# A change to a kernel

A Trainium2 kernel in raw Bass. Each change is traced through the code before it is run; then its result is given, and at the end why.

## The inputs

From the reference program:

~~~python
kernel_name = 'mk_prb_d1_jaxref_r2_9d93a5'
~~~

The reference program's inputs, by name, type and shape:

~~~text
L0_attn_x: float32 [2, 4096, 512]
L0_attn_A_ssm: float32 [512, 16]
L0_attn_B_ssm: float32 [512, 16]
L0_attn_C_ssm: float32 [512, 16]
L0_attn_D_ssm: float32 [512]
L0_attn_scale1: float32 [512]
L0_attn_scale2: float32 [512]
L0_attn_w1: float32 [512, 2048]
L0_attn_b1: float32 [2048]
L0_attn_w2: float32 [2048, 512]
L0_attn_b2: float32 [512]
L0_ffn_w_gate: float32 [1408, 512]
L0_ffn_w_up: float32 [1408, 512]
L0_ffn_w_down: float32 [512, 1408]
~~~

## The kernel

This version passes the check below. Parts that the changes do not touch are left out, as marked.

~~~python
from contextlib import ExitStack
import concourse.bass as bass
from concourse import mybir
ALU = mybir.AluOpType
ACT = mybir.ActivationFunctionType
F32 = mybir.dt.float32
F32R = mybir.dt.float32r
I32 = mybir.dt.int32
AX = mybir.AxisListType.X
P = 128
TOK = 8192
NT = TOK // P
D = 512
KD = D // P
FI = 1408
# ... lines 16 to 18 left out
NF = FI // P
LAG = 3
NP = NT // 2
NW = NP // 2 * NF + LAG
NV = 32
NB = NT // 4
SW = 1
K0 = 11
UW0 = 66
S0 = 99
# ... lines 29 to 36 left out
def first(n):
    return NF * (n // 2) + LAG * (n % 2)
def last(n):
# ... lines 40 to 52 stand in the diff
    JOBS.append(("h", _s - 1))
    if _s in SIDE:
        JOBS.append(SIDE[_s])
JOF = {job: m for m, job in enumerate(JOBS)}
# ... lines 57 to 71 stand in the diff
        return (4, 6)[m % 2]
    return 4 if m < MSSM and JOBS[m][0] == "h" else None
BEFORE = [max((q for q in range(m) if magnitude_bank(q) == magnitude_bank(m)), default=None) for m in range(len(JOBS))]
PLAN = [("bn", t) for t in range(NT)] + [("uw", t) for t in range(NT)]
LOADAT = {p: n for n, p in enumerate(PLAN)}
LATER = PLAN[4:]
ROOTS = [(0, 4), (4, 8), (8, 12), (12, 16)] + [(t, t + 8) for t in range(16, NT, 8)]
def rooted(t):
    return [lo <= t < hi for lo, hi in ROOTS].index(True) + 1
def plan_slice(s):
    def upto(s):
        if s < UW0:
# ... lines 84 to 90 stand in the diff
    b, f = n // 16, n % 16
    if b:
        return [(4 * (b + 1) + (f - 2) // 3, (f - 2) % 3)] if 2 <= f < 14 else []
    steps = [(4 + (f - 5) // 3, 2)] if f in (5, 8, 11, 14) else []
    if 2 <= f < 14 and (f - 2) % 3 < 2:
        steps.append((4 + (f - 2) // 3, (f - 2) % 3))
    return steps
def job_width(m):
    kind, i = JOBS[m]
    if kind == "h":
        return 2 * P * len(pairs(i))
    return CW[(i - 22) // 4] if kind == "w" and i >= 22 else 512
def build(nc, x, A, B, C, Dv, sc1, sc2, w1, b1, w2, b2, wg, wu, wd, cst, out):
    xt = x.rearrange("b (c t) d -> (b c) t d", t=P)
    ot = out.rearrange("b (c t) d -> (b c) t d", t=P)
    r_U = nc.dram_tensor("r_U", [32, P, NT, 16], F32, kind="Internal").ap()
    r_Y = nc.dram_tensor("r_Y", [16, P, P * 16], F32, kind="Internal").ap()
    r_Z = nc.dram_tensor("r_Z", [NT, P, D], F32, kind="Internal").ap()
# ... lines 109 to 114 stand in the diff
            return c.enter_context(nc.sbuf_tensor(name, shape, dt))
        def sem(name):
            return ctx.enter_context(nc.semaphore(name))
        def sems(name, n):
            return [sem(f"{name}{i}") for i in range(n)]
        bank = [ctx.enter_context(nc.psum_tensor(f"bank{i}", [P, 512], F32)) for i in range(8)]
        GB, UB_, DNB, SSB = bank[0], bank[1], [bank[i] for i in (2, 3, 5, 6)], [bank[4], bank[7]]
        VB = bank[7]
# ... lines 123 to 128 left out
        a128 = sbt(ctx, "a128", [P, 2 * NV])
        actx = ExitStack()
        Wd = [sbt(actx, f"Wd{h}", [P, 11, D], F32R) for h in range(2)]
        Wg, Wu = [], []
# ... lines 133 to 139 stand in the diff
        qs = sbt(actx, "qs", [P, 4, 2, 32])
        HT = [sbt(actx, f"HT{h}", [P, 2, 512], F32R) for h in range(2)]
        sg = sbt(actx, "sg", [P, 512])
        st6 = sbt(actx, "st6", [P, 2, 6])
        pctx = ExitStack()
        px = sbt(pctx, "px", [P, 4, D])
        kctx = ExitStack()
# ... lines 147 to 158 left out
        sctx = ExitStack()
# ... lines 160 to 179 left out
        xl1 = sbt(mctx, "xl1", [P, D])
        yl1 = sbt(mctx, "yl1", [P, D])
        for f in (8, 9, 10, 0, 1, 2, 3, 4, 5, 6, 7):
            piece(f)
        G2 = [sbt(mctx, f"G2{h}", [P, 2, D], F32R) for h in range(2)]
        gf = sbt(mctx, "gf", [P, 2, D])
        hT1 = [sbt(mctx, f"hT1{h}", [P, KD, D], F32R) for h in range(2)]
        zx1 = sbt(mctx, "zx1", [P, 4, D])
        sbt(mctx, "pad", [P, (base_ssm - nc.sbuf_base) // 4])
        hT0 = [sbt(mctx, f"hT0{h}", [P, KD, D], F32R) for h in range(2)]
        zx0 = sbt(mctx, "zx0", [P, 4, D])
        xl0 = sbt(mctx, "xl0", [P, D])
        yl0 = sbt(mctx, "yl0", [P, D])
        zl = sbt(mctx, "zl", [P, D])
        b2r = sbt(mctx, "b2r", [P, D])
        vec = sbt(mctx, "vec", [P, 20])
        rs2 = sbt(mctx, "rs2", [P, 2, 4])
        hT = [[hT0[h], hT1[h]] for h in range(2)]
        zx, xl, yl = [zx0, zx1], [xl0, xl1], [yl0, yl1]
        PB, ACC = [bank[7], bank[4]], bank[0:4]
# ... lines 200 to 205 stand in the diff
            sem("g"), sem("gu"), sem("sg"), sem("hm"), sem("t2"), sem("hh"), sem("hl"))
        s_dn, s_z = sem("dn"), sem("z")
        s_bn, s_ba, s_rs, s_rb, s_nb, s_uw = sem("bn"), sem("ba"), sem("rs"), sem("rb"), sem("nb"), sem("uw")
        s_kd, s_ka, s_kE, s_kC, s_kK = sem("kd"), sem("ka"), sem("kE"), sem("kC"), sem("kK")
        s_kR, s_kT, s_kV = sem("kR"), sem("kT"), sem("kV")
        s_uc, s_e, s_scan, s_sb, s_y, s_yo, s_sz = (
            sem("uc"), sem("e"), sem("scan"), sem("sb"), sem("y"), sem("yo"), sem("sz"))
        s_whi, s_wlo, s_xn, s_x1, s_sq, s_r2, s_hs0 = (
            sem("whi"), sem("wlo"), sem("xn"), sem("x1"), sem("sq"), sem("r2"), sem("hs0"))
        s_hs, s_hhi, s_hlo, s_zx0, s_zx1 = sem("hs"), sem("hhi"), sem("hlo"), sem("zx0"), sem("zx1")
        s_w1, s_gl, s_ghi, s_glo, s_w2, s_acc, s_o = (
            sem("w1"), sem("gl"), sem("ghi"), sem("glo"), sem("w2"), sem("acc"), sem("o"))
        d_cs, d_kin, d_xin, d_px = sem("d_cs"), sems("d_kin", 6), sems("d_xin", 4), sems("d_px", 4)
        d_rs, d_a128, d_rW, d_rK = sem("d_rs"), sem("d_a128"), sems("d_rW", 2), sem("d_rK")
        d_rV, d_uo = sem("d_rV"), sems("d_uo", 2)
# ... lines 221 to 226 stand in the diff
        def before(t):
            return t - 1 if 1 <= t <= 4 else t - 2 if t >= 6 else None
# ... lines 229 to 233 left out
        def w_src(i):
            if i < 22:
                return (wg, wu)[i % 2][i // 2 * P:(i // 2 + 1) * P, :]
            c, r = (i - 22) // 4, (i - 22) % 4
            return wd[r * P:(r + 1) * P, CO[c]:CO[c] + CW[c]]
        def job_dst(m):
            kind, i = JOBS[m]
# ... lines 241 to 246 stand in the diff
        def magnitudes(m):
# ... lines 248 to 268 stand in the diff
                kind, i = JOBS[m - 2]
                if kind == "h":
# ... lines 271 to 279 left out
        def sync_program(e):
            def load_w(m):
                if m >= NJ or HEAD[m][0] == "h":
                    return
                kind, i = HEAD[m]
                n = job_width(m)
                if m >= 4:
                    e.wait_ge(s_pa, m - 3)
                e.dma_start(xin[:, m % 4, 0:n], w_src(i) if kind == "w" else xt[i]).then_inc(d_xin[NLOAD[m] % 4], 16)
            def px_load(n):
                if n >= len(PLAN):
                    return
                if n >= 4:
                    kind, t = PLAN[n - 4]
                    e.wait_ge(s_bn if kind == "bn" else s_uw, t + 1)
                e.dma_start(px[:, n % 4], xt[PLAN[n][1]]).then_inc(d_px[n % 4], 16)
            def kernel_w_out(i):
                g, n = i // 4, 4 * (i % 4)
                e.wait_ge(s_kE, 4 * i + 4)
                e.dma_start(r_W[g * P:(g + 1) * P, n * P:(n + 4) * P].rearrange("p (n k) -> p n k", k=P),
                            kE[:, 4 * (i % 2):4 * (i % 2) + 4, 0:P]).then_inc(d_rW[i % 2], 16)
            def kernel_v_out(g):
                e.wait_ge(s_kV, 4 * g + 4)
                e.dma_start(r_V[:, g * P * NST:(g + 1) * P * NST], kV[:].rearrange("p d n -> p (d n)")
                            ).then_inc(d_rV, 16)
            def kernel_row(g):
                e.wait_ge(s_kR, g + 1)
                e.dma_start(r_K[g * P:(g + 1) * P], kR[:]).then_inc(d_rK, 16)
# ... lines 308 to 328 left out
            def v_load(v):
                for h in range(2):
# ... lines 331 to 335 left out
                    for i in range(2):
                        e.dma_start(sV[:, h, :, i], bass.AP(r_V.tensor, NST * (first_channel(v, h) + 16 * i),
                                                            [[D * NST, P], [NST, 4], [1, NST]])).then_inc(d_sV[h], 16)
            def tw_load(v):
# ... lines 340 to 343 left out
                for h in range(2):
                    for i in range(2):
                        e.dma_start(sT[:, h, i], bass.AP(r_K.tensor, 256 * (first_channel(v, h) + 16 * i),
                                                         [[1, P], [256, 4], [1, P]])).then_inc(d_sT[h], 16)
                    for q in range(4):
                        e.dma_start(sW[32 * q:32 * q + 32, h, q % 2],
                                    bass.AP(r_W.tensor, NST * P * (first_channel(v, h) + q),
# ... lines 351 to 359 stand in the diff
                else:
                    e.wait_ge(s_pa, NJ)
                e.dma_start(xin[:, 2 + t % 2], xt[t]).then_inc(d_xr[t % 2], 16)
            def z_out(t):
                e.wait_ge(s_z, t + 1)
                e.dma_start(r_Z[t], xin[:, 2 + t % 2]).then_inc(d_zo[t % 2], 16)
            def ssm_done():
                e.wait_ge(s_y, NV)
                e.wait_ge(s_yo, 2 * NV)
                e.wait_ge(d_sYo, 16 * 16)
                e.wait_ge(s_sb, 2 * NV)
                e.wait_ge(s_uc, 32)
                e.wait_ge(s_scan, 2 * NV)
            def vectors():
                ssm_done()
                e.dma_start(b2r[:], bass.AP(b2.tensor, 0, [[0, P], [1, D]])).then_inc(d_cv[0], 16)
# ... lines 376 to 379 left out
            def w_load(f):
                if f < 11:
                    e.wait_ge(s_gu, NW - 10 + f)
# ... lines 383 to 387 left out
            def pre_load(t):
# ... lines 389 to 395 left out
                e.dma_start(xl[k][:], xt[t]).then_inc(d_xl[t % 2], 16)
                if p is not None:
                    e.wait_ge(s_sq, p + 1)
                for i in range(2):
                    e.dma_start(yl[k][:].rearrange("p (g i k) -> p g i k", i=2, k=16)[:, :, i],
                                bass.AP(r_Y.tensor, (64 * i + t) * P * 16, [[16, P], [P * P * 16, 16], [1, 16]])
# ... lines 402 to 407 left out
            def prepare(t, part):
# ... lines 409 to 412 left out
                if part == 2:
                    if t < 4:
                        pre_load(t + 1)
                    elif t < NT - 2:
# ... lines 417 to 422 stand in the diff
                        z_out(2 * n + 1)
                    if s == (last(n - 1) + 4 if n else NF):
                        residual_load(2 * n)
                        residual_load(2 * n + 1)
                for n in plan_slice(s):
# ... lines 428 to 433 stand in the diff
                    e.wait_ge(s_ka, 3)
                    e.dma_start(r_s.rearrange("(g p n) -> p g n", p=P, n=NST), ks[:, A8]).then_inc(d_rs, 16)
                for i in range(16):
                    if s == TAPS[2 * i + 1] + 2:
                        kernel_w_out(i)
                    if i % 4 == 3 and s == TAPS[2 * i + 1] + 3:
                        kernel_row(i // 4)
                        kernel_v_out(i // 4)
                if s == S0 - 2:
                    u_load(0)
                    v_load(0)
                    tw_load(0)
                    u_load(1)
                if 0 <= k < 2 * NV:
                    v = k // 2
                    if k % 2 == 0 and v + 2 < NV:
                        u_load(v + 2)
                    if k % 2:
                        if v + 1 < NV:
                            v_load(v + 1)
                            tw_load(v + 1)
# ... lines 455 to 462 stand in the diff
            load_w(1)
            px_load(2)
# ... lines 465 to 467 left out
            for m in range(NJ):
                load_w(m + 3)
                if m == 20:
                    for n in range(4, 7):
                        px_load(n)
                    for n, par in enumerate((A, B, C)):
                        e.dma_start(kA[:, n], par.rearrange("(g p) n -> p g n", p=P)).then_inc(d_kin[n], 16)
                    e.dma_start(kv[:, 0], col(Dv), allow_slow_non_contiguous=True).then_inc(d_kin[3], 16)
# ... lines 476 to 481 stand in the diff
                    vectors()
                    pre_load(0)
# ... lines 484 to 493 left out
            for n in range(2, 16 * NB + 2):
# ... lines 495 to 506 left out
        def tensor_program(e):
            def turn(m):
                nk = job_width(m) // P
                for k in range(nk):
                    if k == 0:
                        e.wait_ge(s_ph, m + 1)
                        if TPOS[m] == 1:
                            e.wait_ge(d_cs, 16)
                        elif m < NJ and TPOS[m] >= 3:
# ... lines 516 to 528 stand in the diff
                        ins.then_inc(s_tr, 1)
            def minus_high(m):
                nk = job_width(m) // P
                e.wait_ge(s_hi, TPOS[m])
                if TPOS[m] == 1:
                    e.wait_ge(s_ni, 1)
                e.matmul(turned(m).rearrange("p (k c) -> p k c", c=P), nI[:], job_dst(m)[0], start=False, stop=True,
                         skip_group_check=True
                         ).then_inc(s_ng, 1)
            def gu_half(w, bi, part=range(KD)):
                f, n = w % NF, 2 * P * len(pairs(w))
                W, bk = ((Wg[f], GB), (Wu[f], UB_))[bi]
                for k in part:
# ... lines 542 to 550 stand in the diff
                                       start=(k == 0 and p_ == 0), stop=(k == KD - 1 and p_ == 2))
                        if k == KD - 1 and p_ == 2:
                            ins.then_inc((s_g, s_gu)[bi], 1)
            def down(w, part=None):
                f = w % NF
                tiles = [2 * n + j for n in pairs(w) for j in range(2)]
                for a, t in enumerate(tiles):
                    if part is not None and a != part:
                        continue
                    n = t // 2
                    for p_, (hh, wh) in enumerate(PASSES):
                        if a == 0 and p_ == 0:
                            e.wait_ge(s_hl, w + 1)
                            e.wait_ge(s_lo, max(TPOS[JOF["w", 22 + 4 * (f // 4) + r]] for r in range(4)))
                        if w == first(n) and n >= 2 and p_ == 0:
                            e.wait_ge(s_z, 2 * (n - 2) + t % 2 + 1)
                        if w == LAG and t % 4 == 2 and p_ == 0:
                            e.wait_ge(s_lo, NTH)
                            e.wait_ge(s_q, NJ)
                        ins = e.matmul(DNB[t % 4][:], HT[hh][:, w % 2, a * P:(a + 1) * P], Wd[wh][:, f, :],
                                       start=(w == first(n) and p_ == 0), stop=(w == last(n) and p_ == 2))
                        if a == len(tiles) - 1 and p_ == 2:
                            ins.then_inc(s_dn, 1)
            def kernel_turn(j):
                e.wait_ge(s_kC, j + 1)
                if j % 4 == 0 and j:
                    e.wait_ge(s_kV, j // 4)
                elif j == 0:
                    e.wait_ge(s_lo, NTH)
                e.matmul(VB[:, j % 4 * P:(j % 4 + 1) * P], kC[:, j % 4], ident, is_transpose=True, start=True, stop=True
                         ).then_inc(s_kT, 1)
            def ssm_states(v):
                e.wait_ge(s_uc, v + 1)
                if v:
# ... lines 585 to 591 stand in the diff
                    for q in range(4):
                        ins = e.matmul(SSB[0][32 * q:32 * q + 32, P * h:P * h + P],
                                       sV[:, h, q].rearrange("p i n -> p (i n)"), sUc[:, v % 2, :, 4 * h + q, :],
                                       start=True, stop=True, skip_group_check=True)
                    ins.then_inc(s_e, 1)
            def ssm_outputs(v):
                if v:
                    e.wait_ge(s_yo, 2 * v)
# ... lines 600 to 620 left out
                ins.then_inc(s_y, 1)
            def window(s):
                k = s - S0
# ... lines 624 to 630 stand in the diff
                if s >= NW:
                    mlp1(s - NW)
                if 2 <= s <= NW:
                    down(s - 2)
                if 0 <= k < 2 * NV and k % 2 == 0:
                    ssm_states(k // 2)
                j = tap_pair(s - 1)
                if j is not None:
                    kernel_turn(j)
                    kernel_turn(j + 1)
            def h_turn(t):
                X = xl[slot(t)]
                T = bank[7] if t < 4 else [bank[5], bank[6]][t % 2]
                e.wait_ge(s_hs0, t + 1)
                if t == 0:
                    e.wait_ge(s_yo, 2 * NV)
                elif t < 4:
                    e.wait_ge(s_hlo, t)
                elif t < 6:
# ... lines 650 to 656 left out
            def mlp1(n):
# ... lines 658 to 665 left out
                if n == 1:
                    e.wait_ge(s_yo, 2 * NV)
# ... lines 668 to 709 left out
        def vector_program(e):
# ... lines 711 to 737 left out
            def h_mult(w):
                n = job_width(JOF["h", w])
                e.wait_ge(s_sg, w + 1)
                e.wait_ge(s_gu, w + 1)
                e.tensor_tensor(sg[:, 0:n], UB_[:, 0:n], sg[:, 0:n], ALU.mult).then_inc(s_hm, 1)
            def h_rows(w):
                m = JOF["h", w]
                n = job_width(m)
                wait_qa(e, m)
                e.wait_ge(s_hm, w + 1)
                e.transpose(qa[:, m % 4, 0:n], sg[:, 0:n]).then_inc(s_src, 1)
            def h_back(w):
                m = JOF["h", w]
                n = job_width(m)
                e.wait_ge(s_ph, m + 1)
                e.transpose(qb[:, m % 2, 0:n], qa[:, m % 4, 0:n]).then_inc(s_t2, 1)
            def x_norm(m, slot_, wait):
                i = JOBS[m][1]
                wait()
                e.wait_ge(s_rb, rooted(i))
                wait_qa(e, m)
                e.tensor_scalar(qa[:, m % 4], xin[:, slot_], mv[:, i, 0:1], rst[:, i // 8, 0, i % 8:i % 8 + 1],
                                ALU.subtract, ALU.mult).then_inc(s_src, 1)
            def biggest(m):
                n = job_width(m)
                s_ = qs[:, m % 4, 0, 0:n // 16]
# ... lines 764 to 771 stand in the diff
                    e.wait_ge(s_ph, m - 3)
                e.tensor_reduce(s_, blk(job_in(m)), AX, ALU.max, apply_absolute_value=True).then_inc(s_mx, 1)
            def inverse(m):
                nb = job_width(m) // 16
                e.wait_ge(s_sc, m + 1)
                e.reciprocal(qs[:, m % 4, 1, 0:nb], qs[:, m % 4, 0, 0:nb]).then_inc(s_rc, 1)
            def front(m):
                s_ = qs[:, m % 4, 0, 0:job_width(m) // 16]
# ... lines 780 to 783 left out
            def mid_a(m):
                Aa, Bb = qa[:, m % 4, 0:job_width(m)], magnitudes(m)
                e.wait_ge(s_ab, m + 1)
                e.scalar_tensor_tensor(Aa, Bb, FLOOR, Aa, ALU.max, ALU.add).then_inc(s_t, 1)
            def mid_b(m):
                n = job_width(m)
                Aa, Bb = qa[:, m % 4, 0:n], magnitudes(m)
                e.wait_ge(s_t, m + 1)
                if magnitude_bank(m) is not None:
                    wait_qb(e, m)
                e.scalar_tensor_tensor(qb[:, m % 2, 0:n], Bb, FLOOR, Aa, ALU.max, ALU.subtract).then_inc(s_q, 1)
            def low(m):
                nk = job_width(m) // P
                hi, lo = job_dst(m)
# ... lines 798 to 803 stand in the diff
                if t >= 2:
                    e.wait_ge(s_ba, t - 1)
# ... lines 806 to 808 left out
            def batch_rsqrt(r):
                lo, hi = ROOTS[r]
                b, w = lo // 8, hi - lo
                v = rtmp[:, 0].rearrange("p (a c) -> p a c", a=2)[:, :, 0:w]
                t = rtmp[:, 1].rearrange("p (a c) -> p a c", a=2)[:, :, 0:w]
                var = mv[:, lo:hi, 1]
                def var_eps():
                    e.wait_ge(s_ba, hi)
# ... lines 817 to 872 left out
            def z_add(t):
                e.wait_ge(s_dn, last(t // 2) + 1)
                e.wait_ge(d_xr[t % 2], 16 * (t // 2 + 1))
                e.tensor_tensor(xin[:, 2 + t % 2], DNB[t % 4][:], xin[:, 2 + t % 2], ALU.add).then_inc(s_z, 1)
            todo = []
            def window(s):
                k = s - S0
                h, x_ = h_job(s), side(s)
# ... lines 881 to 888 stand in the diff
                    ssm_scan(k // 2, 0)
                for n in range(NP):
                    if s == last(n) + 3:
                        z_add(2 * n)
                        z_add(2 * n + 1)
                for n in plan_slice(s):
                    kind, t = LATER[n]
                    if kind == "bn":
# ... lines 897 to 905 stand in the diff
                    prepare((s - PRE0) // 3 - 1, 2)
                if outputs:
                    ssm_scan(k // 2, 1)
                if fronted is not None:
                    mid_a(fronted)
                    mid_b(fronted)
                mid_a(h)
                mid_b(h)
# ... lines 914 to 922 stand in the diff
                for r in range(2):
                    n = 2 * f + r
                    hi, lo = Wp[f][0][:, r], Wp[f][1][:, r]
                    e.wait_ge(s_whi, n + 1)
                    e.tensor_tensor(lo, Wr[f][:, r], hi.bitcast(F32), ALU.subtract).then_inc(s_wlo, 1)
            def tile_add(t):
                X, Y = xl[slot(t)][:], yl[slot(t)][:]
                e.wait_ge(d_xl[t % 2], 16 * (t // 2 + 1))
                e.tensor_scalar(X, X, mv[:, t, 0:1], rst[:, t // 8, 0, t % 8:t % 8 + 1], ALU.subtract, ALU.mult
# ... lines 932 to 935 left out
            def tile_root(t):
# ... lines 937 to 939 left out
                e.tensor_scalar(vv, ss, 1.0 / D, 1e-6, ALU.mult, ALU.add).then_inc(s_r2, 1)
                n_rs[1] += 1
                for step in rsqrt(1, s_r2, vv, yy, tt):
# ... lines 943 to 977 left out
            for m in range(NJ + 2):
                if m < NJ:
                    if HEAD[m][0] == "x":
                        x_norm(m, m % 4, lambda: e.wait_ge(d_xin[NLOAD[m] % 4], 16 * (NLOAD[m] // 4 + 1)))
# ... lines 982 to 1004 left out
            for n in range(2, 16 * NB + 2):
# ... lines 1006 to 1011 left out
                if n < 16 * NB:
# ... lines 1013 to 1017 left out
        def scalar_program(e):
            def magnitude(m):
                n = job_width(m)
                e.wait_ge(s_pa, m + 1)
                if magnitude_bank(m) is None:
                    wait_qb(e, m)
                elif BEFORE[m] is not None:
# ... lines 1025 to 1038 stand in the diff
                    e.wait_ge(s_rc, m + 1)
                    e.activation(r_, r_, ACT.Copy, scale=SHRINK).then_inc(s_rw, 1)
            def low(m):
                e.wait_ge(s_ng, TPOS[m])
                e.activation(job_dst(m)[1], turned(m).rearrange("p (k c) -> p k c", c=P), ACT.Copy).then_inc(s_lo, 1)
            def h_high(w):
                m = JOF["h", w]
                n = job_width(m)
                e.wait_ge(s_t2, w + 1)
                if w >= 2:
                    e.wait_ge(s_dn, w - 1)
                e.activation(HT[0][:, w % 2, 0:n], qb[:, m % 2, 0:n], ACT.Copy).then_inc(s_hh, 1)
            def silu(w):
                n = 2 * P * len(pairs(w))
                e.wait_ge(s_g, w + 1)
                if w >= 1:
                    e.wait_ge(s_src, NSOURCE[JOF["h", w - 1]])
                e.activation(sg[:, 0:n], GB[:, 0:n], ACT.Silu).then_inc(s_sg, 1)
# ... lines 1057 to 1083 left out
            def kernel_v(i):
# ... lines 1085 to 1088 left out
                e.activation(kV[:].rearrange("p d n -> p n d")[:, n:n + 4], VB[:].rearrange("p (n d) -> p n d", d=P),
                             ACT.Copy).then_inc(s_kV, 1)
# ... lines 1091 to 1108 left out
            def ssm_inputs(v):
# ... lines 1110 to 1112 left out
                e.activation(sUc[:, v % 2].rearrange("p i c k -> p k (i c)"), sU[:], ACT.Copy).then_inc(s_uc, 1)
            def ssm_result(v):
# ... lines 1115 to 1117 left out
                to = sY[:].rearrange("p t (j h r b) -> p j r h b t", j=2, h=2, r=2, b=2)
                for r in range(2):
                    e.activation(to[:, v % 2, r], SSB[r][:].rearrange("p (h b t) -> p h b t", h=2, b=2)[:, :, :, ::-1],
# ... lines 1121 to 1130 stand in the diff
                    silu(s)
                if s in (K0 - 3, K0 - 2):
                    kernel_heads(s - K0 + 3)
                if s - 2 in TAPS[1::2]:
                    kernel_v(TAPS.index(s - 2) // 2)
                j = tap_pair(s)
                if j is not None:
# ... lines 1138 to 1144 left out
                if 0 <= k < 2 * NV - 2 and k % 2 == 0:
                    ssm_inputs(k // 2 + 1)
                if side(s) is not None:
                    magnitude(side(s))
                if 0 <= k < 2 * NV and k % 2:
                    ssm_result(k // 2)
            def w_high(f):
                for r in range(2):
                    if r == 0:
                        e.wait_ge(d_wl[f], 32)
                    e.activation(Wp[f][0][:, r], Wr[f][:, r], ACT.Copy).then_inc(s_whi, 1)
# ... lines 1156 to 1193 left out
            e.activation(nI[:], ident, ACT.Copy, scale=-1.0).then_inc(s_ni, 1)
# ... lines 1195 to 1221 left out
        def gpsimd_program(e):
# ... lines 1223 to 1226 left out
            def scaled(m):
                kind, i = JOBS[m]
                n = job_width(m)
                e.wait_ge(s_rc, m + 1)
                if kind == "w" and m >= NJ:
                    r_ = qs[:, m % 4, 1, 0:n // 16]
                    e.tensor_scalar(r_, r_, SHRINK, None, ALU.mult).then_inc(s_rw, 1)
                if kind == "w":
                    e.wait_ge(s_rw, NWEIGHT[m])
                    wait_qa(e, m)
                e.tensor_tensor(blk(qa[:, m % 4, 0:n]), blk(job_in(m)), bc(qs[:, m % 4, 1, 0:n // 16], n // 16),
                                ALU.mult).then_inc(s_pa, 1)
            def dequant(m):
                n = job_width(m)
                e.wait_ge(s_q, m + 1)
                e.tensor_tensor(blk(qa[:, m % 4, 0:n]), blk(qb[:, m % 2, 0:n]), bc(qs[:, m % 4, 0, 0:n // 16], n // 16),
                                ALU.mult).then_inc(s_ph, 1)
            def h_low(w):
                m = JOF["h", w]
                n = job_width(m)
# ... lines 1247 to 1252 stand in the diff
                e.wait_ge(s_kC, j + 1)
                if n == 0:
# ... lines 1255 to 1275 left out
            def window(s):
                k = s - S0
                h, x_, fronted = h_job(s), side(s), side(s - 1)
# ... lines 1279 to 1281 left out
                if 0 <= k < 2 * NV and k % 2:
                    ssm_mask(k // 2, 0)
                    ssm_mask(k // 2, 1)
# ... lines 1285 to 1290 stand in the diff
                    kernel_sum(j + 1)
                if k == -2:
# ... lines 1293 to 1296 left out
                if x_ is not None:
                    scaled(x_)
            def tile_z(t):
# ... lines 1300 to 1306 left out
                elif t == 4:
# ... lines 1308 to 1336 left out
        def _(e):
            sync_program(e)
        @block.tensor
        def _(e):
            tensor_program(e)
        @block.vector
        def _(e):
            vector_program(e)
        @block.scalar
        def _(e):
            scalar_program(e)
        @block.gpsimd
        def _(e):
# ... lines 1350 to 1364 left out
def kernel(**inputs):
# ... lines 1366 to 1371 left out
    for name in _INS + ["constants"]:
        a = _np.ascontiguousarray(constants() if name == "constants" else inputs[name])
        arrays[f"in_{name}_dram"] = a
        args.append(nc.dram_tensor(f"in_{name}_dram", a.shape, _mybir.dt.from_np(a.dtype), kind="ExternalInput").ap())
    shape = tuple(inputs["L0_attn_x"].shape)
    args.append(nc.dram_tensor("out_0_dram", shape, F32, kind="ExternalOutput").ap())
# ... lines 1378 to 1380 left out
~~~

## The check

Each version is built for the chip and then run in the instruction-level simulator with its race detector on. The run must end, and the outputs must be finite and agree with the reference within bounds. A version can fail by a data race, a semaphore race, a deadlock, NaN or inf, wrong values, a read of memory that it has not written, or a refusal by the build. The simulator fills memory that was never written with NaN and refuses most reads of bytes that still belong to an earlier tile.

## Change 1, to the kernel above

~~~diff
--- before.py
+++ after.py
@@ -40,13 +40,15 @@
     return first(n) + NF - 1
 def pairs(w):
     return sorted((n for n in range(NP) if first(n) <= w <= last(n)), key=lambda n: n % 3)
-HEAD = ([("w", i) for i in range(14)] + [("x", 0), ("x", 1)] + [("w", i) for i in range(14, 28)]
+HEAD = ([("w", i) for i in range(14)] + [("x", 0), ("x", 1)] + [("w", i) for i in range(14, 29)]
         + [("x", 2), ("x", 3)])
 NJ = len(HEAD)
-SIDE = {w - 27: ("w", w) for w in range(28, 34)}
-SIDE.update({7: ("x", 4), 8: ("x", 5), NF - 1: ("x", 6), NF: ("x", 7)})
-SIDE.update({NF * i + o: ("x", 4 * i + j) for i in range(2, NB) for o, j in ((-7, 0), (-4, 1), (-2, 2), (-1, 3))})
+SIDE = {1: ("w", 29), 2: ("w", 30), 3: ("w", 31), 4: ("w", 32), 5: ("x", 4), 6: ("w", 33), 7: ("x", 5), 8: ("x", 6),
+        10: ("x", 7)}
+SIDE.update({NF * i + o: ("x", 4 * i + j) for i in range(2, NB) for o, j in ((-9, 0), (-7, 1), (-3, 2), (-2, 3))})
 SIDES = [SIDE[s] for s in sorted(SIDE)]
+PLACE = [q % 2 if q < 6 else (q + 1) % 2 for q in range(len(SIDES))]
+EARLIER = [max((p for p in range(q) if PLACE[p] == PLACE[q]), default=None) for q in range(len(SIDES))]
 SWIN = {job: s for s, job in SIDE.items()}
 JOBS = list(HEAD)
 for _s in range(SW, NW + 1):
@@ -57,15 +59,15 @@
 NWEIGHT = [sum(k == "w" for k, _ in JOBS[:m + 1]) for m in range(len(JOBS))]
 NSOURCE = [m + 1 - NWEIGHT[m] for m in range(len(JOBS))]
 NLOAD = [sum(k != "h" for k, _ in HEAD[:m]) for m in range(NJ)]
-TURNS = [m for m, (k, _) in enumerate(JOBS) if k != "h"]
+TURNS = [m for m, (k, _) in enumerate(JOBS) if k == "w" or m < NJ and k == "x"]
+XTURNS = [m for m, (k, _) in enumerate(JOBS) if k == "x" and m >= NJ]
+XPOS = {m: n + 1 for n, m in enumerate(XTURNS)}
 TPOS = {m: n + 1 for n, m in enumerate(TURNS)}
 NTH = sum(m < NJ for m in TURNS)
 def side(s):
     return JOF[SIDE[s]] if s in SIDE else None
 def h_job(s):
     return JOF["h", s - 1] if SW <= s <= NW else None
-def in_gate(s):
-    return s < UW0 - 1 or S0 - 1 <= s <= S0 + 2 * NV
 MSSM = JOF["h", S0 - 4]
 def magnitude_bank(m):
     if m < NJ:
@@ -84,7 +86,7 @@
             return 0 if s < SW else min(s, 4) if s < 8 else min(s - 3, NT - 4)
         return NT - 4 + min(NT, 2 * (s - UW0 + 1))
     return range(upto(s - 1) if s else 0, max(upto(s), upto(s - 1) if s else 0))
-TAPS = [s for s in range(K0, S0) if s - 2 not in SIDE][0:32]
+TAPS = [s for s in range(K0, S0) if s - 3 not in SIDE][0:32]
 def tap_pair(s):
     return 2 * TAPS.index(s) if s in TAPS else None
 def mlp_steps(n):
@@ -109,6 +111,7 @@
     r_K = nc.dram_tensor("r_K", [D, 256], F32, kind="Internal").ap()
     r_W = nc.dram_tensor("r_W", [D, NST * P], F32, kind="Internal").ap()
     r_V = nc.dram_tensor("r_V", [P, D * NST], F32, kind="Internal").ap()
+    r_X = nc.dram_tensor("r_X", [2, P, D], F32, kind="Internal").ap()
     r_s = nc.dram_tensor("r_s", [D * NST], F32, kind="Internal").ap()
     with ExitStack() as ctx:
         def sbt(c, name, shape, dt=F32):
@@ -133,7 +136,10 @@
         for f in range(NF):
             Wg.append([sbt(actx, f"Wg{f}{h}", [P, KD, P], F32R) for h in range(2)])
             Wu.append([sbt(actx, f"Wu{f}{h}", [P, KD, P], F32R) for h in range(2)])
-        XT = [sbt(actx, f"XT{h}", [P, 3, KD, 2 * P], F32R) for h in range(2)]
+        XT = [sbt(actx, "XT0", [P, 3, KD, 2 * P], F32R)]
+        with ExitStack() as wctx:
+            XW = sbt(wctx, "XW", [P, 3, KD, 2 * P])
+        XT.append(sbt(actx, "XT1", [P, 3, KD, 2 * P], F32R))
         xin = sbt(actx, "xin", [P, 4, 512])
         qa = sbt(actx, "qa", [P, 4, 512])
         qb = sbt(actx, "qb", [P, 2, 512])
@@ -200,6 +206,7 @@
         mctx.close()
         s_mx, s_sc, s_rc, s_rw, s_pa, s_ab = sem("mx"), sem("sc"), sem("rc"), sem("rw"), sem("pa"), sem("ab")
         s_ni = sem("ni")
+        s_xt, s_xh, s_xlo = sem("xt"), sem("xh"), sem("xlo")
         s_t, s_q, s_ph, s_src, s_tr, s_hi, s_ng, s_lo = (
             sem("t"), sem("q"), sem("ph"), sem("src"), sem("tr"), sem("hi"), sem("ng"), sem("lo"))
         s_g, s_gu, s_sg, s_hm, s_t2, s_hh, s_hl = (
@@ -221,6 +228,7 @@
         d_sU, d_sV, d_sW, d_sT, d_sYo = sem("d_sU"), sems("d_sV", 2), sems("d_sW", 2), sems("d_sT", 2), sem("d_sYo")
         d_xs, d_xr, d_zo, d_cv, d_wl = (
             sems("d_xs", 2), sems("d_xr", 2), sems("d_zo", 2), sems("d_cv", 3), sems("d_wl", 16))
+        d_so, d_xb = sems("d_so", 2), sems("d_xb", 2)
         d_xl, d_yl, d_zl, d_oo = sems("d_xl", 2), sems("d_yl", 2), sem("d_zl"), sems("d_oo", 8)
         def slot(t):
             return 0 if t < 4 else t % 2
@@ -241,6 +249,9 @@
             if kind == "w":
                 return w_dst(i)
             return [h[:, i // 2 % 3, :, i % 2 * P:(i % 2 + 1) * P] for h in XT]
+        def whole(m):
+            i = JOBS[m][1]
+            return XW[:, i // 2 % 3, :, i % 2 * P:(i % 2 + 1) * P]
         def inputs(h, w, k):
             u = [n % 3 for n in pairs(w)]
             return XT[h][:, u[0], k, :] if len(u) == 1 else XT[h][:, u[0]:u[1] + 1:u[1] - u[0], k, :]
@@ -248,21 +259,27 @@
             b = magnitude_bank(m)
             return (qb[:, m % 2] if b is None else bank[b])[:, 0:job_width(m)]
         def turned(m):
-            if m < NJ:
-                b = bank[(5, 7)[TPOS[m] % 2]]
-            else:
-                s = SWIN[JOBS[m]] + 2
-                b = GB if in_gate(s) else bank[7] if s < S0 else bank[4]
-            return b[:, 0:job_width(m)]
+            return (bank[(5, 7)[TPOS[m] % 2]] if m < NJ else GB)[:, 0:job_width(m)]
+        def place(m):
+            return PLACE[SIDES.index(JOBS[m])]
+        def loads(m):
+            return PLACE[:SIDES.index(JOBS[m]) + 1].count(place(m))
+        def returns(m):
+            return sum(place(p) == place(m) for p in XTURNS[:XPOS[m]])
         def job_in(m):
             n = job_width(m)
             if JOBS[m][0] != "w":
                 return qa[:, m % 4, 0:n]
-            return xin[:, m % 4 if m < NJ else SIDES.index(JOBS[m]) % 2, 0:n]
+            return xin[:, m % 4 if m < NJ else place(m), 0:n]
         def wait_qa(e, m):
             if m >= 4:
                 kind, i = JOBS[m - 4]
-                e.wait_ge(s_t2 if kind == "h" else s_tr, i + 1 if kind == "h" else TPOS[m - 4])
+                if kind == "h":
+                    e.wait_ge(s_t2, i + 1)
+                elif m - 4 in TPOS:
+                    e.wait_ge(s_tr, TPOS[m - 4])
+                else:
+                    e.wait_ge(d_so[XPOS[m - 4] % 2], 16 * ((XPOS[m - 4] + 1) // 2))
         def wait_qb(e, m):
             if m >= 2:
                 e.wait_ge(s_ph, m - 1)
@@ -351,9 +368,27 @@
                                             [[16 * NST * P, 2], [P, NST], [1, P]])).then_inc(d_sW[h], 16)
             def side_load(q):
                 kind, i = SIDES[q]
-                e.wait_ge(s_pa, NJ if q < 2 else JOF[SIDES[q - 2]] + 1)
-                e.dma_start(xin[:, q % 2, 0:job_width(JOF[SIDES[q]])], w_src(i) if kind == "w" else xt[i]
-                            ).then_inc(d_xs[q % 2], 16)
+                p = EARLIER[q]
+                if p is None:
+                    e.wait_ge(s_pa, NJ)
+                elif SIDES[p][0] == "w":
+                    e.wait_ge(s_pa, JOF[SIDES[p]] + 1)
+                else:
+                    e.wait_ge(s_xt, XPOS[JOF[SIDES[p]]])
+                e.dma_start(xin[:, PLACE[q], 0:job_width(JOF[SIDES[q]])], w_src(i) if kind == "w" else xt[i]
+                            ).then_inc(d_xs[PLACE[q]], 16)
+            def tile_out(m):
+                n = XPOS[m]
+                e.wait_ge(s_ph, m + 1)
+                e.dma_start(r_X[n % 2], qa[:, m % 4]).then_inc(d_so[n % 2], 16)
+            def tile_back(m):
+                n = XPOS[m]
+                e.wait_ge(d_so[n % 2], 16 * ((n + 1) // 2))
+                e.wait_ge(s_pa, m + 1)
+                for q in range(4):
+                    e.dma_start(xin[32 * q:32 * q + 32, place(m)].rearrange("p (k r i) -> p k r i", k=KD, r=4),
+                                bass.AP(r_X.tensor, n % 2 * P * D + 32 * q, [[D, 32], [P, KD], [32 * D, 4], [1, 32]])
+                                ).then_inc(d_xb[place(m)], 16)
             def residual_load(t):
                 if t >= 2:
                     e.wait_ge(d_zo[t % 2], 16 * (t // 2))
@@ -417,6 +452,8 @@
                         pre_load(t + 2)
             def window(s):
                 k = s - S0
+                if side(s - 2) in XPOS:
+                    tile_back(side(s - 2))
                 for n in range(NP):
                     if s == last(n) + 3:
                         z_out(2 * n)
@@ -428,6 +465,8 @@
                     px_load(LOADAT[LATER[n]] + 3)
                     if LATER[n][0] == "uw":
                         u_out(LATER[n][1])
+                if side(s - 1) in XPOS:
+                    tile_out(side(s - 1))
                 if -40 <= k < -8:
                     decay_load(k + 40)
                 if s == K0:
@@ -455,8 +494,9 @@
                         if v % 2:
                             e.wait_ge(s_yo, 2 * v + 2)
                             e.dma_start(r_Y[v // 2], sY[:].rearrange("p t k -> p (t k)")).then_inc(d_sYo, 16)
-                if s in SIDE and SIDES.index(SIDE[s]) + 1 < len(SIDES):
-                    side_load(SIDES.index(SIDE[s]) + 1)
+                for q, p in enumerate(EARLIER):
+                    if p is not None and s == SWIN[SIDES[p]] + (3 if SIDES[p][0] == "x" else 0):
+                        side_load(q)
             load_w(0)
             px_load(0)
             px_load(1)
@@ -476,6 +516,7 @@
                     e.dma_start(kv[:, 1], col(sc1), allow_slow_non_contiguous=True).then_inc(d_kin[4], 16)
                     e.dma_start(kI[:], cst[:, C_IOTA:C_N]).then_inc(d_kin[5], 16)
             side_load(0)
+            side_load(1)
             for s in range(SW, NW + 1):
                 window(s)
                 if s == PRE0 - 1:
@@ -516,13 +557,7 @@
                             e.wait_ge(s_lo, TPOS[m] - 2)
                         if m >= NJ:
                             e.wait_ge(s_lo, TPOS[m] - 1)
-                            s = SWIN[JOBS[m]] + 2
-                            if in_gate(s):
-                                e.wait_ge(s_sg, s + 1)
-                            elif s > S0:
-                                e.wait_ge(s_yo, 2 * NV)
-                            else:
-                                e.wait_ge(s_kV, 16)
+                            e.wait_ge(s_sg, SWIN[JOBS[m]] + 3)
                     ins = e.matmul(turned(m)[:, k * P:(k + 1) * P], qa[:, m % 4, k * P:(k + 1) * P], ident,
                                    is_transpose=True, start=(k == 0 or m >= NJ), stop=(m >= NJ or k == nk - 1))
                     if k == nk - 1:
@@ -542,9 +577,11 @@
                     for p_, (xh, wh) in enumerate(PASSES):
                         if k == 0 and p_ == 0:
                             needs = [JOF["w", 2 * f + bi]] + [JOF["x", 2 * p + j] for p in pairs(w) for j in range(2)]
-                            if in_gate(w - 1) and w - 3 in SIDE:
+                            if side(w - 3) in TPOS:
                                 needs.append(side(w - 3))
-                            e.wait_ge(s_lo, max(TPOS[m] for m in needs))
+                            e.wait_ge(s_lo, max(TPOS[m] for m in needs if m in TPOS))
+                            if max(needs) in XPOS:
+                                e.wait_ge(s_xlo, max(XPOS[m] for m in needs if m in XPOS))
                             if w >= 1:
                                 e.wait_ge((s_sg, s_hm)[bi], w)
                         ins = e.matmul(bk[:, 0:n], W[wh][:, k, :], inputs(xh, w, k),
@@ -585,7 +622,6 @@
                     e.wait_ge(s_yo, 2 * v)
                 else:
                     e.wait_ge(s_q, MSSM)
-                    e.wait_ge(s_lo, max(TPOS[side(w)] for w in SIDE if w + 2 < S0 - 1))
                     e.wait_ge(s_kV, 16)
                 for h in range(2):
                     e.wait_ge(d_sV[h], 32 * (v + 1))
@@ -624,7 +660,7 @@
                 if s < NW:
                     gu_half(s, 0)
                     gu_half(s, 1)
-                if side(s - 2) is not None:
+                if side(s - 2) in TPOS:
                     turn(side(s - 2))
                 if 0 <= k < 2 * NV and k % 2:
                     ssm_outputs(k // 2)
@@ -764,8 +800,7 @@
                 if JOBS[m][0] == "w" and m < NJ:
                     e.wait_ge(d_xin[NLOAD[m] % 4], 16 * (NLOAD[m] // 4 + 1))
                 elif JOBS[m][0] == "w":
-                    q = SIDES.index(JOBS[m])
-                    e.wait_ge(d_xs[q % 2], 16 * (q // 2 + 1))
+                    e.wait_ge(d_xs[place(m)], 16 * loads(m))
                 else:
                     e.wait_ge(s_src, NSOURCE[m])
                 if m >= 4:
@@ -798,6 +833,12 @@
                 tin = turned(m).rearrange("p (k c) -> p k c", c=P)
                 e.wait_ge(s_hi, TPOS[m])
                 e.tensor_tensor(lo, tin, hi.bitcast(F32), ALU.subtract).then_inc(s_lo, 1)
+            def x_turn(m):
+                n = JOBS[m][1] // 2
+                e.wait_ge(d_xb[place(m)], 64 * returns(m))
+                if n >= 3:
+                    e.wait_ge(s_gu, last(n - 3) + 1)
+                e.transpose(whole(m), xin[:, place(m)].rearrange("p (k c) -> p k c", c=P)).then_inc(s_xt, 1)
             def stats(t):
                 n = LOADAT["bn", t]
                 e.wait_ge(d_px[n % 4], 16 * (n // 4 + 1))
@@ -881,8 +922,10 @@
                 fronted, low_x = side(s - 1), side(s - 3)
                 outputs = 0 <= k < 2 * NV and k % 2
                 h_mult(s - 1)
-                if low_x is not None:
+                if low_x in TPOS:
                     low(low_x)
+                elif low_x is not None:
+                    x_turn(low_x)
                 h_rows(s - 1)
                 front(h)
                 if outputs:
@@ -897,9 +940,9 @@
                         stats(t)
                     if kind == "bn" and t + 1 == ROOTS[rooted(t) - 1][1]:
                         todo.extend(batch_rsqrt(rooted(t) - 1))
-                for step in todo[0:3]:
+                for step in todo[0:6 if s < 14 else 3]:
                     step()
-                del todo[0:3]
+                del todo[0:6 if s < 14 else 3]
                 if PRE0 <= s < PRE0 + 12 and (s - PRE0) % 3 == 1:
                     prepare((s - PRE0) // 3, 1)
                 if PRE0 + 3 <= s < PRE0 + 15 and (s - PRE0) % 3 == 0:
@@ -914,9 +957,8 @@
                 if s in (K0 - 2, K0 - 1):
                     kernel_heads(s - K0 + 2)
                 if x_ is not None:
-                    q = SIDES.index(SIDE[s])
                     if SIDE[s][0] == "x":
-                        x_norm(x_, q % 2, lambda: e.wait_ge(d_xs[q % 2], 16 * (q // 2 + 1)))
+                        x_norm(x_, place(x_), lambda: e.wait_ge(d_xs[place(x_)], 16 * loads(x_)))
                     front(x_)
                 h_back(s - 1)
             def w_low(f):
@@ -1025,14 +1067,13 @@
                     e.wait_ge(s_q, BEFORE[m] + 1)
                 e.activation(magnitudes(m), qa[:, m % 4, 0:n], ACT.Abs, scale=BIG).then_inc(s_ab, 1)
             def high(m):
-                kind, i = JOBS[m]
-                nk = job_width(m) // P
                 hi, _ = job_dst(m)
                 tin = turned(m).rearrange("p (k c) -> p k c", c=P)
                 e.wait_ge(s_tr, TPOS[m])
-                if kind == "x" and i >= 6:
-                    e.wait_ge(s_gu, last(i // 2 - 3) + 1)
                 e.activation(hi, tin, ACT.Copy).then_inc(s_hi, 1)
+            def x_high(m):
+                e.wait_ge(s_xt, XPOS[m])
+                e.activation(job_dst(m)[0], whole(m), ACT.Copy).then_inc(s_xh, 1)
             def weight_inverse(m):
                 if HEAD[m][0] == "w":
                     r_ = qs[:, m % 4, 1, 0:job_width(m) // 16]
@@ -1121,10 +1162,12 @@
                                  ACT.Copy).then_inc(s_yo, 1)
             def window(s):
                 k = s - S0
-                if side(s - 3) is not None:
+                if side(s - 3) in TPOS:
                     high(side(s - 3))
                 if s - 2 >= SW - 1:
                     h_high(s - 2)
+                if side(s - 3) in XPOS:
+                    x_high(side(s - 3))
                 if h_job(s) is not None:
                     magnitude(h_job(s))
                 if s < NW:
@@ -1247,6 +1290,10 @@
                 hi, lo = [h[:, w % 2, 0:n] for h in HT]
                 e.wait_ge(s_hh, w + 1)
                 e.tensor_tensor(lo, qb[:, m % 2, 0:n], hi.bitcast(F32), ALU.subtract).then_inc(s_hl, 1)
+            def x_low(m):
+                hi, lo = job_dst(m)
+                e.wait_ge(s_xh, XPOS[m])
+                e.tensor_tensor(lo, whole(m), hi.bitcast(F32), ALU.subtract).then_inc(s_xlo, 1)
             def kernel_sum(j):
                 g, n = j // NST, j % NST
                 row, tap = kR[:, 0:P], kC[:, j % 4]
@@ -1285,6 +1332,8 @@
                 if fronted is not None:
                     dequant(fronted)
                 dequant(h)
+                if side(s - 3) in XPOS:
+                    x_low(side(s - 3))
                 j = tap_pair(s - 1)
                 if j is not None:
                     kernel_sum(j)
~~~

### Trace

1. Hunks in order.
- HEAD gains w28, so NJ goes from 32 to 33. SIDE gets new windows. PLACE and EARLIER are new.
- TURNS drops side x jobs, and XTURNS/XPOS take them. in_gate is gone.
- TAPS excludes s-3 instead of s-2.
- r_X is a new DRAM tensor. XW shares XT1's bytes. New semaphores: s_xt, s_xh, s_xlo, d_so, d_xb.
- whole/place/loads/returns are new, and turned uses GB for side weights. wait_qa gets a d_so branch.
- side_load is reordered. tile_out and tile_back are added to the sync window.
- turn and gu_half waits are edited, and ssm_states loses an s_lo wait.
- x_turn (vector), x_high (scalar) and x_low (gpsimd) are added. The todo quota is 6 before window 14.

2. Constants. NT=64, NP=32, NF=11, NW=16·11+3=179. SIDE windows are 1,2,3,4,6 (weights), 5,7,8,10 (x4..x7), then 11i-9, -7, -3, -2: 13,15,19,20, 24,26,30,31, 35,37,41,42, and last 156,158,162,163.

3. Is the layout right? tile_back puts X[32r+p, 128k+32q+i] at xin[32q+p, 128k+32r+i]. A 32x32 block transpose gives XW[32q+a, k, 32r+b] = X[32r+b, 128k+32q+a]. That is the transposed tile, so values hold.

4. Does XW sharing XT1 destroy live data?
- x_turn for pair n waits `s_gu >= last(n-3)+1`. For x6, n=3, last(0)=10, window 11: s_gu 11, so both halves of matmul window 10 are complete. For i=2, pair 4: x8 turns at window 16 and last(1)=13.
- x_high waits s_xt. x_low waits s_xh and then overwrites the same elements in place.
- Pair 3 is first read at window 14, and x7 is finished in window 13. `s_xlo` in gu_half guards the read. Side weights never hide an x in max(needs), because they matter at w=4..9, where only x0..x3 are used.

5. xin places. PLACE is 0,1,0,1,0,1,1,0,1,0,... x4 (window 5, place 0) returns in window 7 and turns in 8. Its successor x6 loads at the end of sync window 8 after s_xt 1, and x_norm(x6) comes after x_turn(x4) in vector window 8. x5→x7 is the same at window 10. Later loads come 2 to 3 windows ahead of use. Counts: d_xs is 16 per load, d_xb is 4·16=64 per return. Both match.

6. r_X reuse. tile_out of n+2 has no direct wait on tile_back of n. For x4→x6, vector passes d_xb in window 8 (x_turn), then mid_b(x6) in window 9 gives s_q, then s_ph, then tile_out. That chain orders them. Later pairs are at least 5 windows apart.

7. Does x4 at window 5 find its root? stats(7) is in window 4 (upto(4)=4). Six steps in each of windows 4 and 5 make 12. The old code had 3 each in windows 4..7, also 12. x8 at 13: stats(11) is in window 11, giving 18 steps. No self-wait by vector arises.

8. GB for side weights. The turn of w29 in window 3 waits s_sg 4, and gu_half(4) waits its s_lo through side(1). Banks 4 and 7 are no longer touched by side turns, so the waits removed in turn and ssm_states guarded nothing that remains.

9. TAPS by hand. Excluded are 11,13,16,18,22,23,27,29,... The list is 12,14,15,17,19,20,21,24,25,26,28,30,... So TAPS[7]=24 and TAPS[8]=25, and TAPS[31]=61. The old list was 11,14,15,16,18,19,21,24,25,..., with the same TAPS[7] and TAPS[8].

10. Does the new blocking wait in sync fit with the kernel-row output? `kernel_row(i // 4)` is issued at `s == TAPS[2*i+1] + 3`. For i=3 this is sync window 27. It stores `kR[:]`, a buffer with no group index.
- Gpsimd's kernel_sum uses `row = kR[:, 0:P]` for every group. It is called when tap_pair(s-1) exists. In gpsimd window 26, tap_pair(25)=16, so kernel_sum(16) has g=1, n=0 and starts group 1 in the same kR.
- That group cannot overwrite kR before the group 0 DMA has read it. The body after `if n == 0:` is left out. But the previous version is race-free with the same single buffer and the same windows 26 and 27, so gpsimd must be held there until kernel_row(0) completes (d_rK).

11. What stands before kernel_row(0) in sync window 27? The new lines `if side(s - 1) in XPOS: tile_out(side(s - 1))` stand above it. At s=27, side(26) is x13 (i=3, offset -7). tile_out does `e.wait_ge(s_ph, m + 1)`.
- s_ph for x13 comes from gpsimd's dequant(fronted) in window 27.
- Its scaled(x13) also stands in gpsimd window 26, after the kernel_sum calls.

12. The cycle: gpsimd window 26, kernel_sum(16), waits for the kernel_row(0) DMA. Sync has not issued it, because it sits at tile_out(x13). tile_out(x13) needs s_ph from gpsimd window 27, which lies behind kernel_sum(16) in gpsimd's program. Neither queue can skip ahead. In the old program nothing in sync window 27 waited on that later gpsimd work: kernel_row(0) needs s_kR 1, from kernel_sum(15) in window 25, and px_load needs vector's earlier stats.

13. Could another printed path release it? Only sync_program issues kernel_row, once per group, and only gpsimd increments s_ph. Row 0 cannot come sooner, as TAPS[7]+3 is fixed. No line breaks the cycle.

14. Remaining places. wait_qa through d_so: x5 in window 7 waits for x4's store, issued in sync window 6. h8 in window 9 waits for x5's store from window 8. Both are satisfiable. Seven added semaphores stay within the 256 on the core, of which some are reserved. XW adds no space. Whether the builder accepts the 3-D view in e.transpose is not stated in the Trainium skill, and nothing printed speaks against it.

15. Weighing. Data flow, slots and counts close. The one fault found is the sync/gpsimd cycle at windows 26 and 27. It is certain on every schedule if the left-out kR wait stands where the single buffer demands it. The forecast is a deadlock.

Verdict before the run: it deadlocks (chance of passing: 14 in 100).

### Result

The version deadlocked.

~~~text
DeadlockException: Deadlock detected!
simulate(): machine quiescent with 9 timeline(s) still parked — deadlock:
  Core 0: PL waits for SP, SP waits for PL.
  Core 0: PL is stuck at I-34853 (TensorCopy, kernel.py:1306): d_rK (Sem186) is 0 and must be >= 16. SP I-326 (DMACopy, kernel.py:324) would add 16, but comes 1 instruction after I-324, where SP is stuck; 3 more instructions would add to it.
  Core 0: SP is stuck at I-324 (DMACopy, kernel.py:383): ph (Sem112) is 73 and must be >= 74. PL I-34864 (TensorTensor, kernel.py:1285) would add 1, but comes 6 instructions after I-34853, where PL is stuck; 203 more instructions would add to it.
  Core 0: PE is stuck at I-4290 (EventSemaphore, just before kernel.py:607): hl (Sem124) is 25 and must be >= 26. PL I-34860 (TensorTensor, kernel.py:1292) would add 1, but comes 4 instructions after I-34853, where PL is stuck; 153 more instructions would add to it.
  Core 0: ACT is stuck at I-30413 (EventSemaphore, just before kernel.py:1068): pa (Sem104) is 73 and must be >= 74. PL I-34858 (TensorTensor, kernel.py:1280) would add 1, but comes 3 instructions after I-34853, where PL is stuck; 203 more instructions would add to it.
  Core 0: DVE is stuck at I-21122 (TensorScalarPtr, kernel.py:822): ab (Sem105) is 73 and must be >= 74. ACT I-30414 (Activation, kernel.py:1068) would add 1, but comes 1 instruction after I-30413, where 
~~~

## Trying a fix

Step 12 found it. PL's `d_rK` 0 of 16 at I-34853 is step 10's row wait; SP's `ph` 73 of 74 at I-324 is `tile_out(x13)`, job 73. The message is cut at DVE. Repair: `kernel_row` must precede `tile_out` in the window.

~~~diff
--- before.py
+++ after.py
@@ -466,6 +466,4 @@
                     if LATER[n][0] == "uw":
                         u_out(LATER[n][1])
-                if side(s - 1) in XPOS:
-                    tile_out(side(s - 1))
                 if -40 <= k < -8:
                     decay_load(k + 40)
@@ -479,4 +477,6 @@
                         kernel_row(i // 4)
                         kernel_v_out(i // 4)
+                if side(s - 1) in XPOS:
+                    tile_out(side(s - 1))
                 if s == S0 - 2:
                     u_load(0)
~~~

In window 27 the row now goes out on `s_kR` 1, which lies behind PL already, and `kernel_v_out(0)` needs scalar window 26 before its stuck `magnitude`. The later rows, windows 39, 51 and 64, meet no such cycle. `tile_back` needs `s_pa` only from two windows back. The stores still precede their uses. Risk remains in the left-out waits of `decay_load` and in races or values after window 27, which the deadlock hid. Passing is likelier than not. Chance of passing: 70 in 100.

The patched version passed the check.

The run confirms the cure: Sync now issues group 0's row before it waits at `tile_out(x13)`, and the later windows pass too; it was not run on a chip. "Must precede `tile_out` in the window" is too narrow: a row issued in an earlier window would serve. The forecast's "behind PL already" rests on the left-out line that raises `s_kR`. `tile_out` gives up its place ahead of `decay_load` and the kernel stores.

## Why change 1 failed

While an in-order queue blocks on a wait, it reaches no later DMA, so that wait may not depend on work that first needs one of those DMAs. The rule comes from the code and the message. The earlier kernel had the same windows 26 and 27 but no `tile_out` in between. A chip would hang too: the two waits need each other whatever the timing, and the Trainium skill's page "Debugging Trainium Hangs" names unsatisfiable semaphore waits as a usual cause of a hang.

The trace in hindsight. The forecast was right. Steps 10 to 12 decided it.

Step 6 is false in "Later pairs are at least 5 windows apart": x5 and x7 stand in windows 7 and 10, 3 apart, ordered by the same chain as x4 and x6.

Step 14 is false in "h8 in window 9 waits for x5's store": h8 is job 49 and looks at job 45, an h job. x5 is job 46, so h9, job 50 in window 10, waits.

Step 12 omits `z_out(6)` and `z_out(7)`, also in sync window 27, but its claim holds: Sync passed them.

Step 10 inferred the `d_rK` wait from left-out lines; the message confirms it, settling the doubt in step 15.

To carry over. When a change adds a wait to an in-order queue, list the DMAs and other work that stand after it on that queue. For each, check whether whatever must satisfy the new wait first needs that work, directly or through other engines, using the window numbers of both programs.
